# A change to a kernel

A Trainium2 kernel in raw Bass. Each change is traced through the code before it is run; then its result is given, and at the end why.

## The inputs

From the reference program:

~~~python
kernel_name = 'mk_metaformer_d1_conv_nchw256_r4_5e6be4'
~~~

The reference program's inputs, by name, type and shape:

~~~text
x: float32 [8, 64, 16, 16]
L0_conv_w_qkv: float32 [192, 64]
L0_conv_w_dw: float32 [192, 1, 5, 5]
L0_conv_w_pw: float32 [24, 8, 8]
L0_conv_w_proj: float32 [64, 128]
L0_conv_bn_gamma: float32 [64]
L0_conv_bn_beta: float32 [64]
L0_conv_bn_mean: float32 [64]
L0_conv_bn_var: float32 [64]
L0_ffn_Wg: float32 [64, 8]
L0_ffn_bg: float32 [8]
L0_ffn_W1: float32 [8, 64, 256]
L0_ffn_b1: float32 [8, 256]
L0_ffn_W2: float32 [8, 256, 64]
L0_ffn_b2: float32 [8, 64]
~~~

## The kernel

This version passes the check below. Parts that the changes do not touch are left out, as marked.

~~~python
from contextlib import ExitStack
import concourse.bass as bass
from concourse import mybir
import numpy as np
F32 = mybir.dt.float32
F32R = mybir.dt.float32r
ALU = mybir.AluOpType
ACT = mybir.ActivationFunctionType
AX = mybir.AxisListType
B, C, H, W = 8, 64, 16, 16
N = H * W
G, I = 24, 8
QKV = G * I
DY = DX = 5
PAD = DY // 2
HEADS = 16
HD = HEADS * I
HH = HD // 2
KW = HH + 1
NW = HD + HEADS
E, HID, KC = 8, 256, 2
PAIRS = B // 2
TILES = 4
PT = TILES * 128
LN_C_EPS, LN_T_EPS, BN_EPS, ATT_EPS = 1e-6, 1e-5, 1e-5, 1e-15
C_CENTER, C_ONES = 0, 128
C_IDENT = C_ONES + 2
C_HEAD = C_IDENT + 128
C_PAR = C_HEAD + HEADS
C_IOTA = C_PAR + 2
C_END = C_IOTA + E
SELW = (2 * W - 1) * I
LOW = 64
def constants():
    c = np.zeros((128, C_END), np.float32)
    p = np.arange(128)
    half = p // C
    same = half[:, None] == half[None, :]
    c[:, C_CENTER:C_CENTER + 128] = np.eye(128) - same / C
    c[:, C_ONES:C_ONES + 2] = (half[:, None] == np.arange(2)) / C
    c[:, C_IDENT:C_IDENT + 128] = np.eye(128)
    c[:, C_HEAD:C_HEAD + HEADS] = (p // I)[:, None] == np.arange(HEADS)
    c[:, C_PAR:C_PAR + 2] = ((p // H) % 2)[:, None] == np.arange(2)
    c[:, C_IOTA:C_IOTA + E] = np.arange(E)
    s = np.zeros((DX, I, 2 * W - 1, I), np.float32)
    for dx in range(DX):
        for i in range(I):
            s[dx, i, dx - PAD + W - 1, i] = 1
    both = np.zeros((LOW + DX * I, SELW), np.float32)
    both[0:DX * I] = both[LOW:] = s.reshape(DX * I, SELW)
    return c, both
def build(nc, x, w_qkv, w_dw, w_pw, w_proj, vectors, wg, w1, b1, w2, b2, consts, select, out):
    ctx = ExitStack()
    with ctx:
        def sb(name, shape, dt=F32):
            return ctx.enter_context(nc.sbuf_tensor(name, shape, dt))
        def sem(name):
            return ctx.enter_context(nc.semaphore(name))
        X = sb("X", [128, 4 * N])
        CST = sb("CST", [128, C_END])
        SELF = sb("SELF", [LOW + DX * I, SELW])
        WDF = sb("WDF", [LOW + DX * I, G * DY])
        PW = sb("PW", [128, G, I])
        WQ = sb("WQ", [128, QKV])
        WQC = sb("WQC", [128, QKV])
        WARM = sb("WARM", [128, 128])
        WP = sb("WP", [128, C])
        VEC = sb("VEC", [128, 4 * C + E])
        WG = sb("WG", [128, E])
# ... lines 70 to 73 left out
        INV = sb("INV", [128, 2, C])
        BIAS = sb("BIAS", [128, C])
        HALF = sb("HALF", [128, C])
        EULER = sb("EULER", [128, 16])
        EPS1 = sb("EPS1", [128, 1])
        WPS = sb("WPS", [128, 2, C])
        WPM = sb("WPM", [128, 1])
        SEL = sb("SEL", [LOW + DX * I, SELW], F32R)
        WD = sb("WD", [LOW + DX * I, G * DY], F32R)
        WGS = sb("WGS", [128, 2, E], F32R)
        WT = sb("WT", [2 * E, 2, N])
        W1H, W1L = sb("W1H", [128, E * HID], F32R), sb("W1L", [128, E * HID], F32R)
        RS = sb("RS", [128, G, DY, W])
        BAND = sb("BAND", [128, G * DY * 128])
        XP = sb("XP", [128, 4 * N])
        SQ = sb("SQ", [128, 4 * N])
        DEV1 = sb("DEV1", [128, 16])
        NWT = sb("NWT", [128, 3, 16])
        R1 = sb("R1", [128, 8, 2])
        MS = sb("MS", [128, 16, 3 * HD])
        QP = sb("QP", [128, G, H * B])
        XB = sb("XB", [128, 2, 16, C])
        XBM = sb("XBM", [128, 16])
        SQ2 = sb("SQ2", [128, 2, TILES, C + 1])
        KR = sb("KR", [128, PAIRS, 4, HD])
        VM = sb("VM", [128, PAIRS, 2, 4, 2, KW])
        KV = sb("KV", [128, 2, 2, NW])
        DEN = sb("DEN", [128, 2, TILES, HEADS])
        SM = sb("SM", [128, PAIRS, 2, TILES])
        XS = sb("XS", [128, PAIRS, PT], F32R)
        PLACE = sb("PLACE", [128, 16, E], mybir.dt.uint32)
        GAP = sb("GAP", [128, 5, 16])
        WDN = sb("WDN", [128, PAIRS, 2, 2, E])
        band = BAND[:, :].rearrange("p (g d m) -> p g d m", g=G, d=DY)
        taken = [0]
        def late(*dims):
            first = taken[0]
            taken[0] += int(np.prod(dims))
            assert taken[0] <= G * DY * 128
            names = " ".join("abcde"[:len(dims)])
            return BAND[:, first:taken[0]].rearrange(f"p ({names}) -> p {names}", **dict(zip("abcde", dims)))
        HRING, IN_MS = 16, 12
        hidden_more = late(HRING - IN_MS, PT)
        QT = late(2, 2, N)
        ATT = late(2, TILES, HD)
        ATTT = late(2, PT)
        X2 = late(8, 2, C)
        XC2 = late(2, TILES, C)
        XN = late(2, TILES, C)
        XHL = late(2, TILES, 2, C)
        LOGITS = late(16, E)
        LARGEST = late(16, E)
        ONEHOT = late(2, 16, E)
        WB = late(2, E, N)
        def hidden(n):
            slot = n % HRING
            return MS[:, :, :].rearrange("p j c -> p (j c)")[:, PT * slot:PT * slot + PT] if slot < IN_MS \
                else hidden_more[:, slot - IN_MS, :]
        outs = XP[:, :].rearrange("p (s n) -> p s n", s=PAIRS)
        WY = SQ[:, PT:PT + 2 * N].rearrange("p (k n) -> p k n", k=2)
        CEN = CST[:, C_CENTER:C_CENTER + 128]
        ONES = CST[:, C_ONES:C_ONES + 2]
        IDT = CST[:, C_IDENT:C_IDENT + 128]
        PAR = CST[:, C_PAR:C_PAR + 2]
        PS = ctx.enter_context(nc.psum_tensor("PS", [128, 8, 512], F32))
        PARTS = 2
        OF_PART = PAIRS // PARTS
        SOFTMAX_PARTS = slice(0, OF_PART * TILES), slice(OF_PART * TILES, PAIRS * TILES)
        CENTER_BANKS, WQC_BANK, VAR_BANK, WARM_BANK = (0, 1), 2, 6, 7
        WARM_UPS = 6
        RS_BANKS = (3, 4, 5, 7)
        XT_BANKS = (3, 4)
        QKV_BANKS = (0, 1), (2, 6), (3, 4), (5, 7)
        SCALED_V, SCALED_S = 8, 8
        ON_POOL = 2
        CONV_RING = (5, 6, 7, 0)
        LAST_Q_BANK = 1
        CHAIN_BANK = (6, 0, 2, 4)
        H_FEW, H_MANY, FEW = (6, 7), (0, 1, 6, 7), 4
        Y_BANKS, LAST_Y_BANKS = (2, 3, 4), (2, 3, 4, 5, 0, 1, 6, 7)
        TOKEN_BANK = 5
        GATE_BANKS = 1, 4
        QUAD = 4
        x_in, centre_in = [sem("x_in_0"), sem("x_in_1")], sem("centre_in")
        cst_in, sel_in, pw_in, wq_in = sem("cst_in"), sem("sel_in"), sem("pw_in"), sem("wq_in")
        vec_in, w1_in, w2_in = sem("vec_in"), sem("w1_in"), sem("w2_in")
        b1_in, b2_in, wp_in = sem("b1_in"), sem("b2_in"), sem("wp_in")
        warm_set = sem("warm_set")
        pads_set = sem("pads_set")
        sel_high, wd_split = sem("sel_high"), sem("wd_split")
        rs_ready, rs_copied, rs_copied_v = sem("rs_ready"), sem("rs_copied"), sem("rs_copied_v")
        centred, sq_ready = sem("centred"), sem("sq_ready")
        wqc_ready, wqc_copied, xp_ready = sem("wqc_ready"), sem("wqc_copied"), sem("xp_ready")
        var_ready, dev1_ready, r1_ready = sem("var_ready"), sem("dev1_ready"), sem("r1_ready")
        qkv_ready, scaled_v, scaled_s = sem("qkv_ready"), sem("scaled_v"), sem("scaled_s")
        qp_first, qp_ready = sem("qp_first"), sem("qp_ready")
# ... lines 170 to 180 left out
        A_KV, A_NUM, A_ATTT, A_XT = 1, 2, 3, 4
        B_QT, B_NUM, B_PROJ = 1, 2, 3
# ... lines 183 to 186 left out
        h_ready, gelu_done, w2_done, y_read = sem("h_ready"), sem("gelu_done"), sem("w2_done"), sem("y_read")
        out_ready, stored, added = sem("out_ready"), sem("stored"), sem("added")
        v_chain = sem("v_chain")
        def by_pixel(t):
            return t.rearrange("p (t q r) -> p r q t", q=4, r=4)
        def pair_tokens(t, k):
            return t[:, 512 * k:512 * k + 512].rearrange("p (r q t) -> p r q t", q=4, r=4)
        def qkv_heads(j, h):
            pair, xr = divmod(j, 4)
            return (MS[:, 4 * (2 * h + pair) + xr, 0:3 * HD].rearrange("p (q h i) -> p h q i", q=3, i=I)[:, 0:8],
                    PS[:, QKV_BANKS[j // 2][h], QKV * (j % 2):QKV * (j % 2) + QKV]
                    .rearrange("p (h q i) -> p h q i", q=3, i=I))
        def head(h):
            return MS[:, :, :].rearrange("p j (q h i) -> p h q j i", q=3, i=I)[:, h]
        def h_bank(n):
            return H_FEW[n % 2] if n < FEW else H_MANY[n % 4]
        def h_before(n):
            return max((m for m in range(n) if h_bank(m) == h_bank(n)), default=None)
        def quarter_rs(k):
            return (RS[:, :, :, 4 * k:4 * k + 4].rearrange("p g d x -> p (g d) x"),
                    PS[:, RS_BANKS[k], 0:480].rearrange("p (x m) -> p m x", x=4))
        def masked_v(s, half, b):
            return (VM[:, s, half, :, b, 0:HH], MS[:, 4 * s:4 * s + 4, 2 * HD + HH * half:2 * HD + HH * half + HH],
                    PAR[:, b:b + 1])
        def y_part(s, e):
            bank, at = (LAST_Y_BANKS[e], 0) if s == PAIRS - 1 else (Y_BANKS[(E * s + e) // 2 % 3], N * (e % 2))
            return bank, at, at + N
        def band_factors(g):
            return (band[:, g].rearrange("p d (x o) -> p (d x) o", o=I),
                    RS[:, g].rearrange("p d x -> p (d x)").unsqueeze(2).broadcast_to([128, DY * W, I]),
                    PW[:, g, :].unsqueeze(1).broadcast_to([128, DY * W, I]))
        spread = nc.dram_tensor("spread_dram", (PAIRS, 2 * E, N), F32, kind="Internal").ap()
        block = ctx.enter_context(nc.Block())
        @block.sync
        def _(sp):
            sp.dma_start(X[:, 0:2 * N], x[:, 0:2 * N]).then_inc(x_in[0], 16)
            sp.dma_start(X[:, 2 * N:4 * N], x[:, 2 * N:4 * N]).then_inc(x_in[1], 16)
            for h in range(2):
                sp.dma_start(WQ[C * h:C * h + C, :], w_qkv).then_inc(wq_in, 16)
            sp.dma_start(PW[:, :, :].rearrange("p g o -> p (g o)"),
                         w_pw.unsqueeze(0).broadcast_to([W, I, QKV])).then_inc(pw_in, 16)
            sp.dma_start(CST[:, C_IDENT:C_END], consts[:, C_IDENT:C_END]).then_inc(cst_in, 16)
            sp.dma_start(VEC[:, :], vectors.unsqueeze(0).broadcast_to([128, 4 * C + E])).then_inc(vec_in, 16)
            sp.dma_start(WP[:, :], w_proj).then_inc(wp_in, 16)
            for h in range(2):
                sp.dma_start(WG[C * h:C * h + C, :], wg).then_inc(w1_in, 16)
                sp.dma_start(W1[C * h:C * h + C, :].rearrange("c (e n) -> c e n", e=E),
                             w1.rearrange("e c n -> c e n")).then_inc(w1_in, 16)
            sp.dma_start(W2[:, :, :].rearrange("p k c -> p (k c)"), w2).then_inc(w2_in, 16)
            sp.dma_start(B1[:, :], b1).then_inc(b1_in, 16)
            for h in range(2):
                sp.dma_start(B2[C * h:C * h + C, :], b2).then_inc(b2_in, 16)
            def spread_weights(s):
                sp.wait_ge(wt_read, s + 1)
                sp.dma_start(spread[s], WT[:, s % 2, :]).then_inc(wt_out, 16)
                sp.wait_ge(wt_out, 16 * (s + 1))
                if s >= 2:
                    sp.wait_ge(y_read, E * (s - 1))
                for quad in range(2):
                    for b in range(2):
                        rows = slice(E * b + QUAD * quad, E * b + QUAD * quad + QUAD)
                        sp.dma_start(WB[C * b:C * b + C, s % 2, QUAD * quad:QUAD * quad + QUAD, :],
                                     spread[s, rows, :].unsqueeze(0).broadcast_to([C, QUAD, N]))\
                            .then_inc(wb_in[s % 2][quad], 16)
            def store(s):
                sp.wait_ge(out_ready, s + 1)
                sp.dma_start(out[2 * s:2 * s + 2].rearrange("b c y x -> (b c) (y x)"), outs[:, s, :]).then_inc(stored, 16)
            spread_weights(0)
            spread_weights(1)
            store(0)
            spread_weights(2)
            store(1)
            spread_weights(3)
            store(2)
            store(3)
            sp.wait_ge(stored, 16 * PAIRS)
        @block.gpsimd
        def _(pool):
            pool.memset(WARM[:, :], 0.0).then_inc(warm_set, 1)
            pool.memset(EPS1[:, :], LN_C_EPS).then_inc(pads_set, 1)
            pool.memset(HALF[:, :], -0.5).then_inc(pads_set, 1)
            pool.memset(EULER[:, :], float(np.e)).then_inc(pads_set, 1)
            pool.memset(SQ2[:, :, :, C:C + 1], LN_T_EPS).then_inc(pads_set, 1)
            pool.memset(KV[:, :, :, :], 0.0).then_inc(pads_set, 1)
            pool.wait_ge(pads_set, 5)
            pool.wait_ge(cst_in, 16)
            pool.tensor_copy(VM[:, :, :, :, :, HH].rearrange("p s h r b -> p (s h r) b"),
                             PAR.unsqueeze(1).broadcast_to([128, 8 * PAIRS, 2])).then_inc(ones_set, 1)
            pool.wait_ge(rs_copied, 3)
            pool.wait_ge(rs_copied_v, 1)
            pool.wait_ge(pw_in, 16)
            for g in range(ON_POOL):
                pool.tensor_tensor(*band_factors(g), ALU.mult).then_inc(band_p, 1)
            pool.wait_ge(vec_in, 16)
            pool.tensor_scalar(INV[:, 0, :], VEC[:, 3 * C:4 * C], BN_EPS, None, ALU.add).then_inc(bn_guarded, 1)
            pool.wait_ge(bn_guarded, 1)
            pool.tensor_tensor(INV[:, 1, 0:C // 2], INV[:, 0, 0:C // 2], HALF[:, 0:C // 2], ALU.pow).then_inc(inv_ready, 1)
            pool.tensor_tensor(INV[:, 1, C // 2:C], INV[:, 0, C // 2:C], HALF[:, C // 2:C], ALU.pow).then_inc(inv_ready, 1)
            def deviation(s):
                pool.wait_ge(v2_ready, s + 1)
                pool.tensor_tensor(SM[:, s, 1, :], SM[:, s, 0, :], HALF[:, 0:TILES], ALU.pow).then_inc(r2_ready, 1)
            def exponential(part):
                tiles = SOFTMAX_PARTS[part]
                pool.wait_ge(gap_ready, part + 1)
                pool.tensor_tensor(GAP[:, 1, tiles], EULER[:, tiles], GAP[:, 0, tiles], ALU.pow).then_inc(exp_ready, 1)
            deviation(0)
            deviation(1)
            deviation(2)
            exponential(0)
            deviation(3)
            exponential(1)
            s = PAIRS - 1
            pool.wait_ge(tokens_read, PAIRS)
            for e in range(E - 1):
                pool.wait_ge(y_read, E * s + e + 1)
                if e >= 1:
                    pool.wait_ge(added, e)
                pool.tensor_tensor(outs[:, s, :], outs[:, s, :], WY[:, e % 2, :], ALU.add).then_inc(added, 1)
        @block.scalar
        def _(act):
            act.dma_start(CST[:, 0:C_IDENT], consts[:, 0:C_IDENT]).then_inc(centre_in, 16)
            act.dma_start(WDF[:, :], w_dw).then_inc(sel_in, 16)
            act.dma_start(SELF[:, :], select).then_inc(sel_in, 16)
            act.preload_act_table(ACT.Sqrt)
            act.wait_ge(sel_in, 32)
            act.activation(SEL[:, :], SELF[:, :], ACT.Copy).then_inc(sel_high, 1)
            for k in range(2):
                act.wait_ge(centred, k + 1)
                act.activation(pair_tokens(SQ, k), by_pixel(PS[:, CENTER_BANKS[k], :]), ACT.Square).then_inc(sq_ready, 1)
            def scale_qkv(j, h):
                act.wait_ge(qkv_ready, j // 2 + 1)
                to, of = qkv_heads(j, h)
                act.activation(to, of, ACT.Copy, scale=R1[:, j, h:h + 1]).then_inc(scaled_s, 1)
            def copy_rs(k):
                act.wait_ge(rs_ready, k + 1)
                act.activation(*quarter_rs(k), ACT.Copy).then_inc(rs_copied, 1)
            copy_rs(0)
            act.wait_ge(var_ready, 1)
            act.wait_ge(pads_set, 5)
            act.activation(DEV1[:, :], PS[:, VAR_BANK, 0:16], ACT.Sqrt, bias=EPS1[:, :]).then_inc(dev1_ready, 1)
            copy_rs(1)
            copy_rs(2)
            act.wait_ge(r1_ready, 1)
            for j in range(SCALED_S):
                scale_qkv(j, 1)
            def bands(g):
                for o in range(I):
                    i = act.activation(band[:, g].rearrange("p d (x o) -> p o (d x)", o=I)[:, o],
                                       RS[:, g].rearrange("p d x -> p (d x)"), ACT.Copy, scale=PW[:, g, o:o + 1])
                i.then_inc(band_s, 1)
            def split_high():
                act.preload_act_table(ACT.Gelu)
                act.wait_ge(w1_in, 64)
                act.activation(W1H[:, :], W1[:, :], ACT.Copy).then_inc(w_high, 1)
                act.activation(WGS[:, 0, :], WG[:, :], ACT.Copy).then_inc(w_high, 1)
            def relu_k(s, half):
                act.activation(KR[:, s, :, HH * half:HH * half + HH],
                               MS[:, 4 * s:4 * s + 4, HD + HH * half:HD + HH * half + HH], ACT.Relu).then_inc(k_ready, 1)
            def first_heads(s):
                relu_k(s, 0)
                for b in range(2):
                    to, of, one = masked_v(s, 0, b)
                    act.activation(to, of, ACT.Copy, scale=one)
            act.wait_ge(rs_copied, 3)
            act.wait_ge(rs_copied_v, 1)
            act.wait_ge(pw_in, 16)
            bands(2)
            bands(5)
            bands(8)
            act.wait_ge(scaled_v, SCALED_V)
            act.wait_ge(scaled_s, SCALED_S)
            act.wait_ge(cst_in, 16)
            first_heads(0)
            bands(11)
# ... lines 361 to 379 left out
            def copy_attt(s):
                act.wait_ge(a_filled[s], A_ATTT)
                if s >= 2:
                    act.wait_ge(b_filled[s - 2], B_PROJ)
                act.activation(ATTT[:, s % 2, :], PS[:, CHAIN_BANK[s], :], ACT.Copy).then_inc(a_read[s], 1)
            def square_xc(s):
                act.wait_ge(sq2_wanted, s + 1)
                if s >= 2:
                    act.wait_ge(v2_ready, s - 1)
                act.activation(SQ2[:, s % 2, :, 0:C], XC2[:, s % 2], ACT.Square, scale=C ** -0.5).then_inc(sq2_ready, 1)
            def high(s):
                act.wait_ge(xn_ready, s + 1)
                if s >= 2:
                    act.wait_ge(a_filled[s - 2], A_XT)
                act.activation(XHL[:, s % 2, :, 0, :].bitcast(F32R), XN[:, s % 2], ACT.Copy).then_inc(hi_ready, 1)
            def copy_xs(s):
                act.wait_ge(a_filled[s], A_XT)
                act.activation(XS[:, s, :], PS[:, CHAIN_BANK[s], :], ACT.Copy).then_inc(a_read[s], 1)
            def read_tokens(s):
                act.wait_ge(turned, s + 1)
                if s >= 2:
                    act.wait_ge(wt_out, 16 * (s - 1))
                act.activation(WT[:, s % 2, :], PS[0:2 * E, TOKEN_BANK, N:2 * N], ACT.Copy).then_inc(wt_read, 1)
                act.activation(outs[:, s, :], PS[:, TOKEN_BANK, 0:N], ACT.Copy).then_inc(tokens_read, 1)
            def gelu(s, e):
                for k in range(KC * e, KC * e + KC):
                    n = KC * E * s + k
                    act.wait_ge(h_ready, n + 1)
                    if n >= HRING:
                        act.wait_ge(w2_done, (n - HRING) // KC + 1)
                    act.activation(hidden(n), PS[:, h_bank(n), :], ACT.Gelu, bias=B1[:, k:k + 1]).then_inc(gelu_done, 1)
            act.wait_ge(b1_in, 16)
            def second_heads(s):
                relu_k(s, 1)
                if s >= 1:
                    for b in range(2):
                        to, of, one = masked_v(s, 1, b)
                        act.activation(to, of, ACT.Copy, scale=one).then_inc(v_more, 1)
# ... lines 418 to 461 left out
        def _(dve):
            chain = [0]
            def link(i):
                chain[0] += 1
                i.then_inc(v_chain, 1)
                dve.wait_ge(v_chain, chain[0])
            def bands(g):
                dve.tensor_tensor(*band_factors(g), ALU.mult).then_inc(band_v, 1)
            for k in range(2):
                dve.wait_ge(x_in[k], 16)
                dve.tensor_copy(pair_tokens(XP, k), by_pixel(X[:, 512 * k:512 * k + 512])).then_inc(xp_ready, 1)
            dve.wait_ge(sel_in, 32)
            link(dve.tensor_copy(WD[:, :], WDF[:, :]))
            dve.tensor_tensor(WD[LOW:LOW + DX * I, :], WDF[LOW:LOW + DX * I, :], WD[LOW:LOW + DX * I, :].bitcast(F32),
                              ALU.subtract).then_inc(wd_split, 1)
            dve.wait_ge(wqc_ready, 1)
            dve.tensor_copy(WQC[:, :], PS[:, WQC_BANK, 0:QKV]).then_inc(wqc_copied, 1)
            dve.wait_ge(dev1_ready, 1)
            link(dve.reciprocal(NWT[:, 0, :], DEV1[:, :]))
            link(dve.scalar_tensor_tensor(out=NWT[:, 1, :], in0=PS[:, VAR_BANK, 0:16], scalar=LN_C_EPS, in1=NWT[:, 0, :],
                                          op0=ALU.add, op1=ALU.mult))
            link(dve.scalar_tensor_tensor(out=NWT[:, 2, :], in0=NWT[:, 1, :], scalar=-0.5, in1=NWT[:, 0, :],
                                          op0=ALU.mult, op1=ALU.mult))
            dve.scalar_tensor_tensor(out=R1[:, :, :].rearrange("p j h -> p (j h)"), in0=NWT[:, 2, :], scalar=1.5,
                                     in1=NWT[:, 0, :], op0=ALU.add, op1=ALU.mult).then_inc(r1_ready, 1)
            dve.wait_ge(r1_ready, 1)
            def scale_qkv(j):
                dve.wait_ge(qkv_ready, j // 2 + 1)
                to, of = qkv_heads(j, 0)
                dve.tensor_scalar(to, of, R1[:, j, 0:1], None, ALU.mult).then_inc(scaled_v, 1)
            def copy_rs(k):
                dve.wait_ge(rs_ready, k + 1)
                dve.tensor_copy(*quarter_rs(k)).then_inc(rs_copied_v, 1)
            copy_rs(3)
            for j in range(SCALED_V):
                scale_qkv(j)
            dve.wait_ge(scaled_v, SCALED_V)
# ... lines 499 to 501 left out
            def move_head(h):
                dve.wait_ge(conv_ready, h + 1)
                of = PS[:, CONV_RING[h % 4], 0:3 * 128].rearrange("p (q y b) -> p q b y", q=3, b=B)
                if h < 7:
                    dve.transpose(head(8 + h), of).then_inc(conv_moved, 1)
                else:
                    dve.transpose(head(8 + h)[:, 1:3], of[:, 1:3]).then_inc(conv_moved, 1)
            def move_last_q():
                dve.wait_ge(conv_ready, 9)
                dve.transpose(head(15)[:, 0], PS[:, LAST_Q_BANK, 0:128].rearrange("p (y b) -> p b y", b=B))\
                    .then_inc(conv_moved, 1)
            for h in range(8):
# ... lines 514 to 516 left out
                else:
                    dve.transpose(qp[:, 3 * h:3 * h + 3], head(h)).then_inc(qp_ready, 1)
                if h == 1:
                    dve.wait_ge(rs_copied, 3)
                    dve.wait_ge(rs_copied_v, 1)
                    dve.wait_ge(pw_in, 16)
                if h > 0:
                    bands(3 * h)
# ... lines 525 to 527 left out
                if h == 5:
# ... lines 529 to 536 left out
                    dve.scalar_tensor_tensor(out=WPS[:, 1, :], in0=WPM[:, :].broadcast_to([128, C]), scalar=-1.0 / C,
                                             in1=WPS[:, 0, :], op0=ALU.mult, op1=ALU.add).then_inc(wps_ready, 1)
                if h == 6:
                    for k in range(2):
# ... lines 541 to 555 left out
            def read_kv(s):
# ... lines 557 to 566 left out
                dve.tensor_tensor(KV[:, s % 2, :, HD:NW], kv[:, :, HH:KW].broadcast_to([128, 2, HEADS]),
                                  own.broadcast_to([128, 2, HEADS]), ALU.mult).then_inc(a_read[s], 1)
            def attend(s):
                dve.wait_ge(a_filled[s], A_NUM)
# ... lines 571 to 595 left out
            def variance(s):
                dve.wait_ge(sq2_ready, s + 1)
                dve.tensor_reduce(SM[:, s, 0, :], SQ2[:, s % 2], AX.X, ALU.add).then_inc(v2_ready, 1)
            def scale(s):
                dve.wait_ge(r2_ready, s + 1)
                dve.wait_ge(sq2_wanted, s + 1)
                if s >= 2:
                    dve.wait_ge(xh_ready, s - 1)
                dve.tensor_tensor(XN[:, s % 2], XC2[:, s % 2],
                                  SM[:, s, 1, :].unsqueeze(2).broadcast_to([128, TILES, C]), ALU.mult).then_inc(xn_ready, 1)
            def low(s):
                dve.wait_ge(xn_ready, s + 1)
                dve.wait_ge(hi_ready, s + 1)
                dve.tensor_tensor(XHL[:, s % 2, :, 1, :].bitcast(F32R), XN[:, s % 2], XHL[:, s % 2, :, 0, :],
                                  ALU.subtract).then_inc(xh_ready, 1)
# ... lines 611 to 641 left out
                def wide(v):
                    return v.unsqueeze(2).broadcast_to([128, tiles.stop - tiles.start, E])
# ... lines 644 to 658 left out
                def weigh(e):
                    bank, at, end = y_part(s, e)
                    dve.scalar_tensor_tensor(out=WY[:, e % 2, :], in0=PS[:, bank, at:end],
                                             scalar=B2[:, e:e + 1], in1=WB[:, s % 2, e, :], op0=ALU.add, op1=ALU.mult)\
                        .then_inc(y_read, 1)
# ... lines 664 to 685 left out
            def split_low(part):
                cols = slice(E * HID // 2 * part, E * HID // 2 * (part + 1))
                dve.tensor_tensor(W1L[:, cols], W1[:, cols], W1H[:, cols].bitcast(F32), ALU.subtract).then_inc(w_low, 1)
            for b in range(2):
                dve.tensor_scalar(*masked_v(0, 1, b), None, ALU.mult).then_inc(v_ready, 1)
            move_last_q()
            dve.wait_ge(w_high, 2)
            split_low(0)
            read_kv(0)
            split_low(1)
            dve.tensor_tensor(WGS[:, 1, :], WG[:, :], WGS[:, 0, :].bitcast(F32), ALU.subtract).then_inc(w_low, 1)
            read_kv(1)
            attend(0)
# ... lines 699 to 733 left out
        def _(pe):
            def mm(bank, cols, lhsT, rhs, start, stop, parts=128):
                return pe.matmul(PS[0:parts, bank, cols[0]:cols[1]], lhsT, rhs, start=start, stop=stop)
            pe.wait_ge(warm_set, 1)
            for _ in range(WARM_UPS):
                mm(WARM_BANK, (0, 128), WARM[:, :], WARM[:, :], True, True)
            pe.wait_ge(centre_in, 16)
            for k in range(2):
                pe.wait_ge(x_in[k], 16)
                mm(CENTER_BANKS[k], (0, 512), CEN, X[:, 512 * k:512 * k + 512], True, True).then_inc(centred, 1)
            pe.wait_ge(wq_in, 32)
            mm(WQC_BANK, (0, QKV), CEN, WQ[:, :], True, True).then_inc(wqc_ready, 1)
            def variance_of(k):
                pe.wait_ge(sq_ready, k + 1)
                for j in range(4 * k, 4 * k + 4):
                    i = mm(VAR_BANK, (2 * j, 2 * j + 2), SQ[:, 128 * j:128 * j + 128], ONES, True, True)
                if k == 1:
                    i.then_inc(var_ready, 1)
            def rs(k):
                pe.wait_ge(sel_high, 1)
                pe.wait_ge(wd_split, 1)
                for j in range(4):
                    xo = 4 * k + j
                    i = mm(RS_BANKS[k], (120 * j, 120 * j + 120), SEL[:, (W - 1 - xo) * I:(W - 1 - xo) * I + 128],
                           WD[:, :], True, True)
                i.then_inc(rs_ready, 1)
            def qkv(jp):
                for j in (2 * jp, 2 * jp + 1):
                    for h in (0, 1) if j % 2 == 0 else (1, 0):
                        rows = slice(C * h, C * h + C)
                        i = mm(QKV_BANKS[jp][h], (QKV * (j % 2), QKV * (j % 2) + QKV),
                               XP[rows, 128 * j:128 * j + 128], WQC[rows, :], True, True)
                i.then_inc(qkv_ready, 1)
            rs(0)
            variance_of(0)
            variance_of(1)
            rs(1)
            rs(2)
            rs(3)
            pe.wait_ge(wqc_copied, 1)
            pe.wait_ge(xp_ready, 2)
            qkv(0)
            pe.wait_ge(r1_ready, 1)
            qkv(1)
            pe.wait_ge(rs_copied, 2)
            qkv(2)
            pe.wait_ge(rs_copied, 3)
            pe.wait_ge(rs_copied_v, 1)
            qkv(3)
            pe.wait_ge(cst_in, 16)
            pe.wait_ge(scaled_v, 6)
            pe.wait_ge(scaled_s, 6)
            for t in range(8):
                i = pe.transpose(PS[:, XT_BANKS[t // 4], 128 * (t % 4):128 * (t % 4) + 128],
                                 X[:, 128 * t:128 * t + 128], IDT)
                if t % 4 == 3:
                    i.then_inc(xt_ready, 1)
            pe.wait_ge(scaled_v, SCALED_V)
# ... lines 792 to 814 left out
            def kv(s):
                pe.wait_ge(k_ready, PAIRS + s + 1)
                if s == 0:
                    pe.wait_ge(v_ready, 2)
# ... lines 819 to 826 left out
                i.then_inc(a_filled[s], 1)
            def qt(s):
                for r in range(4):
                    i = pe.transpose(PS[:, CHAIN_BANK[s] + 1, 128 * r:128 * r + 128], MS[:, 4 * s + r, 0:HD], IDT)
                i.then_inc(b_filled[s], 1)
            def num(s):
                pe.wait_ge(a_read[s], A_KV)
                pe.wait_ge(b_read[s], B_QT)
                for t in range(TILES):
                    i = mm(CHAIN_BANK[s] + t // 2, (NW * (t % 2), NW * (t % 2) + NW),
                           QT[:, s % 2, t // 2, 128 * (t % 2):128 * (t % 2) + 128], KV[:, s % 2, t // 2, :], True, True)
                    if t == 1:
                        i.then_inc(a_filled[s], 1)
                i.then_inc(b_filled[s], 1)
            def attt(s):
                pe.wait_ge(a_read[s], A_NUM)
                pe.wait_ge(b_read[s], B_NUM)
                for t in range(TILES):
                    i = pe.transpose(PS[:, CHAIN_BANK[s], 128 * t:128 * t + 128], ATT[:, s % 2, t, :], IDT)
                i.then_inc(a_filled[s], 1)
            def proj(s):
                pe.wait_ge(a_read[s], A_ATTT)
                pe.wait_ge(wps_ready, 1)
                for t in range(TILES):
                    i = mm(CHAIN_BANK[s] + 1, (128 * t, 128 * t + 128), ATTT[:, s % 2, 128 * t:128 * t + 128],
                           WPS[:, :, :].rearrange("p k c -> p (k c)"), True, True)
                i.then_inc(b_filled[s], 1)
            def xt(s):
                pe.wait_ge(xh_ready, s + 1)
                for t in range(TILES):
                    i = pe.transpose(PS[:, CHAIN_BANK[s], 128 * t:128 * t + 128],
                                     XHL[:, s % 2, t].rearrange("p k c -> p (k c)"), IDT)
                i.then_inc(a_filled[s], 1)
            def gate(part):
                pairs = range(OF_PART * part, OF_PART * (part + 1))
                for s in pairs:
                    pe.wait_ge(a_read[s], A_XT)
                pe.wait_ge(w_low, 3)
                if part == 0:
                    pe.wait_ge(b_read[1], B_PROJ)
                for s in pairs:
                    for t in range(TILES):
                        at = 2 * E * (TILES * (s - pairs[0]) + t)
                        i = mm(GATE_BANKS[part], (at, at + 2 * E), XS[:, s, 128 * t:128 * t + 128],
                               WGS[:, :, :].rearrange("p k e -> p (k e)"), True, True)
                i.then_inc(gate_ready, 1)
            def tokens(s):
                if s == 0:
                    pe.wait_ge(b_read[PAIRS - 1], B_PROJ)
                else:
                    pe.wait_ge(tokens_read, s)
                pe.wait_ge(wdn_ready, 2 * (s // OF_PART) + 2)
                for half in range(2):
                    pe.transpose(PS[0:2 * E, TOKEN_BANK, N + 128 * half:N + 128 * half + 128],
                                 WDN[:, s, half].rearrange("p b e -> p (b e)"), IDT)
                for half in range(2):
                    i = pe.transpose(PS[:, TOKEN_BANK, 128 * half:128 * half + 128],
                                     X2[:, 2 * s + half].rearrange("p b c -> p (b c)"), IDT)
                i.then_inc(turned, 1)
            def first_layer(s, e):
                pe.wait_ge(a_read[s], A_XT)
                if s == e == 0:
                    pe.wait_ge(b_read[0], B_PROJ)
                    pe.wait_ge(w_low, 3)
                for k in range(KC * e, KC * e + KC):
                    n = KC * E * s + k
                    if h_bank(n) == GATE_BANKS[0] and n < 2 * FEW:
                        pe.wait_ge(gate_read, 1)
                    if h_before(n) is not None:
                        pe.wait_ge(gelu_done, h_before(n) + 1)
                    elif h_bank(n) == 0:
                        pe.wait_ge(a_read[1], A_XT)
                    for m, w in enumerate((W1H, W1L)):
                        i = mm(h_bank(n), (0, PT), w[:, 128 * k:128 * k + 128], XS[:, s, :], m == 0, m == 1)
                    i.then_inc(h_ready, 1)
            def second_layer(s, e):
                pe.wait_ge(gelu_done, KC * (E * s + e) + KC)
                bank, at, end = y_part(s, e)
                if s == PAIRS - 1:
                    if bank in Y_BANKS:
                        pe.wait_ge(y_read, E * s - 4 + 2 * Y_BANKS.index(bank))
                    elif bank == TOKEN_BANK:
                        pe.wait_ge(tokens_read, PAIRS)
                    else:
                        pe.wait_ge(gelu_done, KC * E * PAIRS - 4 + H_MANY.index(bank) + 1)
                elif E * s + e >= 6:
                    pe.wait_ge(y_read, E * s + 2 * (e // 2) - 4)
# ... lines 914 to 991 left out
def kernel(x, L0_conv_w_qkv, L0_conv_w_dw, L0_conv_w_pw, L0_conv_w_proj, L0_conv_bn_gamma, L0_conv_bn_beta,
# ... lines 993 to 995 left out
    def a(v):
        return np.asarray(v)
    consts, select = constants()
    w_dw = a(L0_conv_w_dw).reshape(G, I, DY, DX).transpose(3, 1, 0, 2).reshape(DX * I, G * DY)
# ... lines 1000 to 1017 left out
    args = [nc.dram_tensor(k, v.shape, mybir.dt.from_np(v.dtype), kind="ExternalInput").ap() for k, v in arrays.items()]
    args.append(nc.dram_tensor("out_0_dram", (B, C, H, W), F32, kind="ExternalOutput").ap())
# ... lines 1020 to 1023 left out
~~~

## The check

Each version is built for the chip and then run in the instruction-level simulator with its race detector on. The run must end, and the outputs must be finite and agree with the reference within bounds. A version can fail by a data race, a semaphore race, a deadlock, NaN or inf, wrong values, a read of memory that it has not written, or a refusal by the build. The simulator fills memory that was never written with NaN and refuses most reads of bytes that still belong to an earlier tile.

## Change 1, to the kernel above

~~~diff
--- before.py
+++ after.py
@@ -23,9 +23,7 @@
 TILES = 4
 PT = TILES * 128
 LN_C_EPS, LN_T_EPS, BN_EPS, ATT_EPS = 1e-6, 1e-5, 1e-5, 1e-15
-C_CENTER, C_ONES = 0, 128
-C_IDENT = C_ONES + 2
-C_HEAD = C_IDENT + 128
+C_HEAD = 0
 C_PAR = C_HEAD + HEADS
 C_IOTA = C_PAR + 2
 C_END = C_IOTA + E
@@ -34,11 +32,6 @@
 def constants():
     c = np.zeros((128, C_END), np.float32)
     p = np.arange(128)
-    half = p // C
-    same = half[:, None] == half[None, :]
-    c[:, C_CENTER:C_CENTER + 128] = np.eye(128) - same / C
-    c[:, C_ONES:C_ONES + 2] = (half[:, None] == np.arange(2)) / C
-    c[:, C_IDENT:C_IDENT + 128] = np.eye(128)
     c[:, C_HEAD:C_HEAD + HEADS] = (p // I)[:, None] == np.arange(HEADS)
     c[:, C_PAR:C_PAR + 2] = ((p // H) % 2)[:, None] == np.arange(2)
     c[:, C_IOTA:C_IOTA + E] = np.arange(E)
@@ -57,6 +50,8 @@
         def sem(name):
             return ctx.enter_context(nc.semaphore(name))
         X = sb("X", [128, 4 * N])
+        CEN = sb("CEN", [128, 128])
+        IDT = sb("IDT", [128, 128])
         CST = sb("CST", [128, C_END])
         SELF = sb("SELF", [LOW + DX * I, SELW])
         WDF = sb("WDF", [LOW + DX * I, G * DY])
@@ -86,7 +81,9 @@
         RS = sb("RS", [128, G, DY, W])
         BAND = sb("BAND", [128, G * DY * 128])
         XP = sb("XP", [128, 4 * N])
-        SQ = sb("SQ", [128, 4 * N])
+        WY = sb("WY", [128, 2, N])
+        STATS = sb("STATS", [128, 16, 6])
+        VAR1 = sb("VAR1", [128, 4, 16])
         DEV1 = sb("DEV1", [128, 16])
         NWT = sb("NWT", [128, 3, 16])
         R1 = sb("R1", [128, 8, 2])
@@ -130,16 +127,12 @@
             return MS[:, :, :].rearrange("p j c -> p (j c)")[:, PT * slot:PT * slot + PT] if slot < IN_MS \
                 else hidden_more[:, slot - IN_MS, :]
         outs = XP[:, :].rearrange("p (s n) -> p s n", s=PAIRS)
-        WY = SQ[:, PT:PT + 2 * N].rearrange("p (k n) -> p k n", k=2)
-        CEN = CST[:, C_CENTER:C_CENTER + 128]
-        ONES = CST[:, C_ONES:C_ONES + 2]
-        IDT = CST[:, C_IDENT:C_IDENT + 128]
         PAR = CST[:, C_PAR:C_PAR + 2]
         PS = ctx.enter_context(nc.psum_tensor("PS", [128, 8, 512], F32))
         PARTS = 2
         OF_PART = PAIRS // PARTS
         SOFTMAX_PARTS = slice(0, OF_PART * TILES), slice(OF_PART * TILES, PAIRS * TILES)
-        CENTER_BANKS, WQC_BANK, VAR_BANK, WARM_BANK = (0, 1), 2, 6, 7
+        STATS_BANKS, WQC_BANK, WARM_BANK = (0, 1, 6, 2), 7, 7
         WARM_UPS = 6
         RS_BANKS = (3, 4, 5, 7)
         XT_BANKS = (3, 4)
@@ -154,16 +147,18 @@
         TOKEN_BANK = 5
         GATE_BANKS = 1, 4
         QUAD = 4
-        x_in, centre_in = [sem("x_in_0"), sem("x_in_1")], sem("centre_in")
+        x_in, dw_in = [sem("x_in_0"), sem("x_in_1")], sem("dw_in")
         cst_in, sel_in, pw_in, wq_in = sem("cst_in"), sem("sel_in"), sem("pw_in"), sem("wq_in")
+        ones_made, ident_made, centre_made = sem("ones_made"), sem("ident_made"), sem("centre_made")
         vec_in, w1_in, w2_in = sem("vec_in"), sem("w1_in"), sem("w2_in")
         b1_in, b2_in, wp_in = sem("b1_in"), sem("b2_in"), sem("wp_in")
         warm_set = sem("warm_set")
         pads_set = sem("pads_set")
         sel_high, wd_split = sem("sel_high"), sem("wd_split")
-        rs_ready, rs_copied, rs_copied_v = sem("rs_ready"), sem("rs_copied"), sem("rs_copied_v")
-        centred, sq_ready = sem("centred"), sem("sq_ready")
-        wqc_ready, wqc_copied, xp_ready = sem("wqc_ready"), sem("wqc_copied"), sem("xp_ready")
+        rs_ready, rs_copied = sem("rs_ready"), sem("rs_copied")
+        tokens_up, stats_done = sem("tokens_up"), sem("stats_done")
+        wqc_ready, wqc_copied = sem("wqc_ready"), sem("wqc_copied")
+        xp_v, xp_s = sem("xp_v"), sem("xp_s")
         var_ready, dev1_ready, r1_ready = sem("var_ready"), sem("dev1_ready"), sem("r1_ready")
         qkv_ready, scaled_v, scaled_s = sem("qkv_ready"), sem("scaled_v"), sem("scaled_s")
         qp_first, qp_ready = sem("qp_first"), sem("qp_ready")
@@ -187,10 +182,12 @@
         h_ready, gelu_done, w2_done, y_read = sem("h_ready"), sem("gelu_done"), sem("w2_done"), sem("y_read")
         out_ready, stored, added = sem("out_ready"), sem("stored"), sem("added")
         v_chain = sem("v_chain")
-        def by_pixel(t):
-            return t.rearrange("p (t q r) -> p r q t", q=4, r=4)
-        def pair_tokens(t, k):
-            return t[:, 512 * k:512 * k + 512].rearrange("p (r q t) -> p r q t", q=4, r=4)
+        def in_token_order(k, part):
+            pixels = slice(2 * part, 2 * part + 2)
+            return (XP[:, 512 * k:512 * k + 512].rearrange("p (r q t) -> p r q t", q=4, r=4)[:, pixels],
+                    X[:, 512 * k:512 * k + 512].rearrange("p (t q r) -> p r q t", q=4, r=4)[:, pixels])
+        def pixel(j, rows):
+            return XP[rows, 128 * j:128 * j + 128]
         def qkv_heads(j, h):
             pair, xr = divmod(j, 4)
             return (MS[:, 4 * (2 * h + pair) + xr, 0:3 * HD].rearrange("p (q h i) -> p h q i", q=3, i=I)[:, 0:8],
@@ -225,7 +222,7 @@
                 sp.dma_start(WQ[C * h:C * h + C, :], w_qkv).then_inc(wq_in, 16)
             sp.dma_start(PW[:, :, :].rearrange("p g o -> p (g o)"),
                          w_pw.unsqueeze(0).broadcast_to([W, I, QKV])).then_inc(pw_in, 16)
-            sp.dma_start(CST[:, C_IDENT:C_END], consts[:, C_IDENT:C_END]).then_inc(cst_in, 16)
+            sp.dma_start(CST[:, :], consts).then_inc(cst_in, 16)
             sp.dma_start(VEC[:, :], vectors.unsqueeze(0).broadcast_to([128, 4 * C + E])).then_inc(vec_in, 16)
             sp.dma_start(WP[:, :], w_proj).then_inc(wp_in, 16)
             for h in range(2):
@@ -263,6 +260,18 @@
         @block.gpsimd
         def _(pool):
             pool.memset(WARM[:, :], 0.0).then_inc(warm_set, 1)
+            pool.memset(IDT[:, :], 1.0).then_inc(ones_made, 1)
+            pool.wait_ge(ones_made, 1)
+            pool.affine_select(out=IDT[:, :], in_=IDT[:, :], pattern=[[1, 128]], compare_op=ALU.is_equal, fill=0.0,
+                               base=0, channel_multiplier=-1).then_inc(ident_made, 1)
+            pool.memset(CEN[:, :], 0.0).then_inc(ones_made, 1)
+            pool.wait_ge(ones_made, 2)
+            for h in range(2):
+                same = slice(C * h, C * h + C)
+                pool.memset(CEN[same, same], -1.0 / C).then_inc(ones_made, 1)
+            pool.wait_ge(ones_made, 4)
+            pool.affine_select(out=CEN[:, :], in_=CEN[:, :], pattern=[[1, 128]], compare_op=ALU.not_equal,
+                               fill=1.0 - 1.0 / C, base=0, channel_multiplier=-1).then_inc(centre_made, 1)
             pool.memset(EPS1[:, :], LN_C_EPS).then_inc(pads_set, 1)
             pool.memset(HALF[:, :], -0.5).then_inc(pads_set, 1)
             pool.memset(EULER[:, :], float(np.e)).then_inc(pads_set, 1)
@@ -272,8 +281,7 @@
             pool.wait_ge(cst_in, 16)
             pool.tensor_copy(VM[:, :, :, :, :, HH].rearrange("p s h r b -> p (s h r) b"),
                              PAR.unsqueeze(1).broadcast_to([128, 8 * PAIRS, 2])).then_inc(ones_set, 1)
-            pool.wait_ge(rs_copied, 3)
-            pool.wait_ge(rs_copied_v, 1)
+            pool.wait_ge(rs_copied, 4)
             pool.wait_ge(pw_in, 16)
             for g in range(ON_POOL):
                 pool.tensor_tensor(*band_factors(g), ALU.mult).then_inc(band_p, 1)
@@ -304,15 +312,15 @@
                 pool.tensor_tensor(outs[:, s, :], outs[:, s, :], WY[:, e % 2, :], ALU.add).then_inc(added, 1)
         @block.scalar
         def _(act):
-            act.dma_start(CST[:, 0:C_IDENT], consts[:, 0:C_IDENT]).then_inc(centre_in, 16)
-            act.dma_start(WDF[:, :], w_dw).then_inc(sel_in, 16)
+            act.dma_start(WDF[:, :], w_dw).then_inc(dw_in, 16)
             act.dma_start(SELF[:, :], select).then_inc(sel_in, 16)
             act.preload_act_table(ACT.Sqrt)
-            act.wait_ge(sel_in, 32)
+            act.wait_ge(x_in[0], 16)
+            act.activation(*in_token_order(0, 1), ACT.Copy).then_inc(xp_s, 1)
+            act.wait_ge(sel_in, 16)
             act.activation(SEL[:, :], SELF[:, :], ACT.Copy).then_inc(sel_high, 1)
-            for k in range(2):
-                act.wait_ge(centred, k + 1)
-                act.activation(pair_tokens(SQ, k), by_pixel(PS[:, CENTER_BANKS[k], :]), ACT.Square).then_inc(sq_ready, 1)
+            act.wait_ge(x_in[1], 16)
+            act.activation(*in_token_order(1, 1), ACT.Copy).then_inc(xp_s, 1)
             def scale_qkv(j, h):
                 act.wait_ge(qkv_ready, j // 2 + 1)
                 to, of = qkv_heads(j, h)
@@ -321,11 +329,14 @@
                 act.wait_ge(rs_ready, k + 1)
                 act.activation(*quarter_rs(k), ACT.Copy).then_inc(rs_copied, 1)
             copy_rs(0)
+            act.wait_ge(wqc_ready, 1)
+            act.activation(WQC[:, :], PS[:, WQC_BANK, 0:QKV], ACT.Copy).then_inc(wqc_copied, 1)
+            copy_rs(1)
             act.wait_ge(var_ready, 1)
             act.wait_ge(pads_set, 5)
-            act.activation(DEV1[:, :], PS[:, VAR_BANK, 0:16], ACT.Sqrt, bias=EPS1[:, :]).then_inc(dev1_ready, 1)
-            copy_rs(1)
+            act.activation(DEV1[:, :], VAR1[:, 3, :], ACT.Sqrt, bias=EPS1[:, :]).then_inc(dev1_ready, 1)
             copy_rs(2)
+            copy_rs(3)
             act.wait_ge(r1_ready, 1)
             for j in range(SCALED_S):
                 scale_qkv(j, 1)
@@ -347,8 +358,7 @@
                 for b in range(2):
                     to, of, one = masked_v(s, 0, b)
                     act.activation(to, of, ACT.Copy, scale=one)
-            act.wait_ge(rs_copied, 3)
-            act.wait_ge(rs_copied_v, 1)
+            act.wait_ge(rs_copied, 4)
             act.wait_ge(pw_in, 16)
             bands(2)
             bands(5)
@@ -467,18 +477,34 @@
                 dve.wait_ge(v_chain, chain[0])
             def bands(g):
                 dve.tensor_tensor(*band_factors(g), ALU.mult).then_inc(band_v, 1)
-            for k in range(2):
+            def order_tokens(k):
                 dve.wait_ge(x_in[k], 16)
-                dve.tensor_copy(pair_tokens(XP, k), by_pixel(X[:, 512 * k:512 * k + 512])).then_inc(xp_ready, 1)
-            dve.wait_ge(sel_in, 32)
+                dve.tensor_copy(*in_token_order(k, 0)).then_inc(xp_v, 1)
+            def statistics(k):
+                for jp in (2 * k, 2 * k + 1):
+                    dve.wait_ge(tokens_up, jp + 1)
+                    for n in range(4):
+                        i = dve.bn_stats(STATS[:, 4 * jp + n, :], PS[:, STATS_BANKS[jp], C * n:C * n + C])
+                i.then_inc(stats_done, 1)
+            order_tokens(0)
+            dve.wait_ge(dw_in, 16)
             link(dve.tensor_copy(WD[:, :], WDF[:, :]))
             dve.tensor_tensor(WD[LOW:LOW + DX * I, :], WDF[LOW:LOW + DX * I, :], WD[LOW:LOW + DX * I, :].bitcast(F32),
                               ALU.subtract).then_inc(wd_split, 1)
-            dve.wait_ge(wqc_ready, 1)
-            dve.tensor_copy(WQC[:, :], PS[:, WQC_BANK, 0:QKV]).then_inc(wqc_copied, 1)
+            statistics(0)
+            order_tokens(1)
+            statistics(1)
+            dve.wait_ge(stats_done, 2)
+            dve.tensor_tensor(VAR1[:, 0, :], STATS[:, :, 1], STATS[:, :, 4], ALU.subtract)
+            link(dve.tensor_tensor(VAR1[:, 1, :], STATS[:, :, 2], STATS[:, :, 5], ALU.add))
+            link(dve.scalar_tensor_tensor(out=VAR1[:, 2, :], in0=VAR1[:, 0, :], scalar=0.25, in1=VAR1[:, 0, :],
+                                          op0=ALU.mult, op1=ALU.mult))
+            dve.scalar_tensor_tensor(out=VAR1[:, 3, :], in0=VAR1[:, 1, :], scalar=1.0 / C, in1=VAR1[:, 2, :],
+                                     op0=ALU.mult, op1=ALU.add).then_inc(var_ready, 1)
+            dve.wait_ge(var_ready, 1)
             dve.wait_ge(dev1_ready, 1)
             link(dve.reciprocal(NWT[:, 0, :], DEV1[:, :]))
-            link(dve.scalar_tensor_tensor(out=NWT[:, 1, :], in0=PS[:, VAR_BANK, 0:16], scalar=LN_C_EPS, in1=NWT[:, 0, :],
+            link(dve.scalar_tensor_tensor(out=NWT[:, 1, :], in0=VAR1[:, 3, :], scalar=LN_C_EPS, in1=NWT[:, 0, :],
                                           op0=ALU.add, op1=ALU.mult))
             link(dve.scalar_tensor_tensor(out=NWT[:, 2, :], in0=NWT[:, 1, :], scalar=-0.5, in1=NWT[:, 0, :],
                                           op0=ALU.mult, op1=ALU.mult))
@@ -489,10 +515,6 @@
                 dve.wait_ge(qkv_ready, j // 2 + 1)
                 to, of = qkv_heads(j, 0)
                 dve.tensor_scalar(to, of, R1[:, j, 0:1], None, ALU.mult).then_inc(scaled_v, 1)
-            def copy_rs(k):
-                dve.wait_ge(rs_ready, k + 1)
-                dve.tensor_copy(*quarter_rs(k)).then_inc(rs_copied_v, 1)
-            copy_rs(3)
             for j in range(SCALED_V):
                 scale_qkv(j)
             dve.wait_ge(scaled_v, SCALED_V)
@@ -517,8 +539,7 @@
                 else:
                     dve.transpose(qp[:, 3 * h:3 * h + 3], head(h)).then_inc(qp_ready, 1)
                 if h == 1:
-                    dve.wait_ge(rs_copied, 3)
-                    dve.wait_ge(rs_copied_v, 1)
+                    dve.wait_ge(rs_copied, 4)
                     dve.wait_ge(pw_in, 16)
                 if h > 0:
                     bands(3 * h)
@@ -737,18 +758,18 @@
             pe.wait_ge(warm_set, 1)
             for _ in range(WARM_UPS):
                 mm(WARM_BANK, (0, 128), WARM[:, :], WARM[:, :], True, True)
-            pe.wait_ge(centre_in, 16)
-            for k in range(2):
-                pe.wait_ge(x_in[k], 16)
-                mm(CENTER_BANKS[k], (0, 512), CEN, X[:, 512 * k:512 * k + 512], True, True).then_inc(centred, 1)
-            pe.wait_ge(wq_in, 32)
-            mm(WQC_BANK, (0, QKV), CEN, WQ[:, :], True, True).then_inc(wqc_ready, 1)
-            def variance_of(k):
-                pe.wait_ge(sq_ready, k + 1)
+            def turn_tokens(k):
+                pe.wait_ge(xp_v, k + 1)
+                pe.wait_ge(xp_s, k + 1)
                 for j in range(4 * k, 4 * k + 4):
-                    i = mm(VAR_BANK, (2 * j, 2 * j + 2), SQ[:, 128 * j:128 * j + 128], ONES, True, True)
-                if k == 1:
-                    i.then_inc(var_ready, 1)
+                    i = pe.transpose(PS[:, STATS_BANKS[j // 2], 128 * (j % 2):128 * (j % 2) + 128],
+                                     pixel(j, slice(0, 128)), IDT[:, :])
+                    if j % 2 == 1:
+                        i.then_inc(tokens_up, 1)
+            def centre_weights():
+                pe.wait_ge(centre_made, 1)
+                pe.wait_ge(wq_in, 32)
+                mm(WQC_BANK, (0, QKV), CEN[:, :], WQ[:, :], True, True).then_inc(wqc_ready, 1)
             def rs(k):
                 pe.wait_ge(sel_high, 1)
                 pe.wait_ge(wd_split, 1)
@@ -762,30 +783,29 @@
                     for h in (0, 1) if j % 2 == 0 else (1, 0):
                         rows = slice(C * h, C * h + C)
                         i = mm(QKV_BANKS[jp][h], (QKV * (j % 2), QKV * (j % 2) + QKV),
-                               XP[rows, 128 * j:128 * j + 128], WQC[rows, :], True, True)
+                               pixel(j, rows), WQC[rows, :], True, True)
                 i.then_inc(qkv_ready, 1)
+            pe.wait_ge(ident_made, 1)
+            turn_tokens(0)
             rs(0)
-            variance_of(0)
-            variance_of(1)
+            turn_tokens(1)
+            centre_weights()
             rs(1)
             rs(2)
+            pe.wait_ge(wqc_copied, 1)
             rs(3)
-            pe.wait_ge(wqc_copied, 1)
-            pe.wait_ge(xp_ready, 2)
+            pe.wait_ge(stats_done, 2)
             qkv(0)
-            pe.wait_ge(r1_ready, 1)
             qkv(1)
-            pe.wait_ge(rs_copied, 2)
+            pe.wait_ge(rs_copied, 3)
             qkv(2)
-            pe.wait_ge(rs_copied, 3)
-            pe.wait_ge(rs_copied_v, 1)
+            pe.wait_ge(rs_copied, 4)
             qkv(3)
-            pe.wait_ge(cst_in, 16)
             pe.wait_ge(scaled_v, 6)
             pe.wait_ge(scaled_s, 6)
             for t in range(8):
                 i = pe.transpose(PS[:, XT_BANKS[t // 4], 128 * (t % 4):128 * (t % 4) + 128],
-                                 X[:, 128 * t:128 * t + 128], IDT)
+                                 X[:, 128 * t:128 * t + 128], IDT[:, :])
                 if t % 4 == 3:
                     i.then_inc(xt_ready, 1)
             pe.wait_ge(scaled_v, SCALED_V)
@@ -827,7 +847,7 @@
                 i.then_inc(a_filled[s], 1)
             def qt(s):
                 for r in range(4):
-                    i = pe.transpose(PS[:, CHAIN_BANK[s] + 1, 128 * r:128 * r + 128], MS[:, 4 * s + r, 0:HD], IDT)
+                    i = pe.transpose(PS[:, CHAIN_BANK[s] + 1, 128 * r:128 * r + 128], MS[:, 4 * s + r, 0:HD], IDT[:, :])
                 i.then_inc(b_filled[s], 1)
             def num(s):
                 pe.wait_ge(a_read[s], A_KV)
@@ -842,7 +862,7 @@
                 pe.wait_ge(a_read[s], A_NUM)
                 pe.wait_ge(b_read[s], B_NUM)
                 for t in range(TILES):
-                    i = pe.transpose(PS[:, CHAIN_BANK[s], 128 * t:128 * t + 128], ATT[:, s % 2, t, :], IDT)
+                    i = pe.transpose(PS[:, CHAIN_BANK[s], 128 * t:128 * t + 128], ATT[:, s % 2, t, :], IDT[:, :])
                 i.then_inc(a_filled[s], 1)
             def proj(s):
                 pe.wait_ge(a_read[s], A_ATTT)
@@ -855,7 +875,7 @@
                 pe.wait_ge(xh_ready, s + 1)
                 for t in range(TILES):
                     i = pe.transpose(PS[:, CHAIN_BANK[s], 128 * t:128 * t + 128],
-                                     XHL[:, s % 2, t].rearrange("p k c -> p (k c)"), IDT)
+                                     XHL[:, s % 2, t].rearrange("p k c -> p (k c)"), IDT[:, :])
                 i.then_inc(a_filled[s], 1)
             def gate(part):
                 pairs = range(OF_PART * part, OF_PART * (part + 1))
@@ -878,10 +898,10 @@
                 pe.wait_ge(wdn_ready, 2 * (s // OF_PART) + 2)
                 for half in range(2):
                     pe.transpose(PS[0:2 * E, TOKEN_BANK, N + 128 * half:N + 128 * half + 128],
-                                 WDN[:, s, half].rearrange("p b e -> p (b e)"), IDT)
+                                 WDN[:, s, half].rearrange("p b e -> p (b e)"), IDT[:, :])
                 for half in range(2):
                     i = pe.transpose(PS[:, TOKEN_BANK, 128 * half:128 * half + 128],
-                                     X2[:, 2 * s + half].rearrange("p b c -> p (b c)"), IDT)
+                                     X2[:, 2 * s + half].rearrange("p b c -> p (b c)"), IDT[:, :])
                 i.then_inc(turned, 1)
             def first_layer(s, e):
                 pe.wait_ge(a_read[s], A_XT)
~~~

### Trace

1. The diff, hunk by hunk.
- Constants: `C_CENTER`, `C_ONES`, `C_IDENT` go; `C_HEAD = 0`, so `C_PAR`=16, `C_IOTA`=18, `C_END`=26.
- Buffers: new `CEN`, `IDT`, `WY`, `STATS`, `VAR1`; `SQ` and its views go.
- Banks: `STATS_BANKS` (0,1,6,2), `WQC_BANK` 2→7; `VAR_BANK` and `CENTER_BANKS` go.
- Semaphores: `dw_in`, `ones_made`, `ident_made`, `centre_made`, `tokens_up`, `stats_done`, `xp_v`, `xp_s` come; `centre_in`, `rs_copied_v`, `centred`, `sq_ready`, `xp_ready` go.
- Helpers `in_token_order` and `pixel` replace `by_pixel` and `pair_tokens`.
- sync: one DMA for all of `CST`.
- gpsimd: builds `IDT` and `CEN`; waits `rs_copied` 4.
- scalar: half the reorder, the `WQC` copy, all four `copy_rs`, `DEV1` from `VAR1`.
- vector: other half of the reorder, `bn_stats`, variance arithmetic; `copy_rs(3)` goes.
- PE: `turn_tokens`, `centre_weights`, new order and waits; `cst_in` and `r1_ready` waits go; `IDT[:, :]` in transposes.

2. Space per partition: +512 +512 (`CEN`, `IDT`), `CST` 284→26 columns −1032, `SQ` −4096, `WY` +2048, `STATS` 16·6·4 = +384, `VAR1` 4·16·4 = +256. Net −1416 bytes. In `constants()`, `half` and `same` fed only the deleted columns; the 26 columns match `CST`.

3. Do `IDT` and `CEN` come out right? `IDT` is set to 1, `ones_made` reaches 1 and is waited for, then `affine_select` keeps where i − p equals 0 and fills 0 elsewhere: the identity. `CEN` is zeroed (`ones_made` 2, waited), then the squares [0:64,0:64] and [64:128,64:128] get −1/64 (4, waited), then entries with i − p not equal to 0 stay and the diagonal becomes 1 − 1/64. That is `np.eye(128) - same / C`. Each threshold equals the count of all increments issued before it, so no other increment can satisfy it early. The Trainium skill warns that Pool cores are not ordered by program order; these waits cover that. It does not state the compare ops of `affine_select`.

4. Token reorder. `part` 0 on the vector engine writes r in 0..1, `part` 1 on the scalar engine r in 2..3, of 512 columns with r outermost; for k=0 that is columns 0–255 and 256–511, for k=1 512–767 and 768–1023. The writes are disjoint. The index map is the old one, sliced. Access patterns have partition plus three free dims (2,4,32). Each waits `x_in[k]`.

5. Does `turn_tokens` read finished data? It waits `xp_v` k+1, `xp_s` k+1 and `ident_made` once. j=0,1 go to bank 0 (columns 0–127, 128–255), j=2,3 to bank 1, j=4,5 to 6, j=6,7 to 2. `tokens_up` counts to 4, once per bank. `statistics` waits jp+1, so the vector engine reads bank 0 while the PE writes bank 1; there is no bank conflict. Transposes are fp32 to fp32, each complete alone.

6. Is the variance the same quantity? Partitions after the transpose are tokens, columns are half·64 + channel. Chunk n of jp sits at index 4·jp+n = 2j+h, the old `VAR_BANK` column, and `R1` flattens the same way. With six entries (count, mean, sum of squared deviations for even and odd elements), variance = (M2e+M2o)/64 + (me−mo)²/4. `VAR1` rows compute exactly that: 0.25·d·d and (1/C)·sum + it. The Trainium skill does not say the `bn_stats` layout; the formula uses fields 1, 2, 4, 5 consistently with the usual one.

7. Vector read-after-write. The first `tensor_tensor` to `VAR1[:, 0, :]` carries no increment. Can its reader see stale bytes? The next instruction is linked, its completion is waited for, and only then does `scalar_tensor_tensor` read row 0. The skill page on VectorE names strict FIFO, and says that a semaphore or one intervening op removes the stale read; both are here. Row 2 is linked before row 3; row 3 signals `var_ready`, waited for by both vector and scalar. `STATS` is guarded by `wait_ge(stats_done, 2)`, whose second increment is on the sixteenth `bn_stats`. All inputs start at partition 0, so the two-quadrant hang does not apply.

8. Bank 7: warm-ups, then `centre_weights` (columns 0–191), both PE. The scalar engine copies after `wqc_ready`; `rs(3)` writes bank 7 after `wqc_copied`. Closed.

9. Bank reuse by `qkv`. qkv(0) uses 0,1 and qkv(1) uses 2,6: `stats_done` 2 covers all four readers, hence no need for the `r1_ready` wait that protected `VAR_BANK`. qkv(2) uses 3,4: `rs_copied` 3 covers quarters 0–2. qkv(3) uses 5,7: 4 covers both, since all quarters are copied in order by one engine. `WQC` and `XP` were already waited for. Readers of `RS` on gpsimd, scalar and vector wait 4.

10. Deadlock. Scalar: reorder 0, `SEL`, reorder 1, quarter 0, `WQC`, quarter 1, `var_ready`, `DEV1`, quarters 2, 3, `r1_ready`. PE: turn 0 (`xp_v` 1, `xp_s` 1), rs(0) (`sel_high`, `wd_split`, which precedes `statistics(0)`), turn 1 (`xp_v` 2, after `statistics(0)`, which needs only `tokens_up` 2), centre, rs(1), rs(2), `wqc_copied` (needs only rs(0) and centre), rs(3), qkv. The vector engine reaches `var_ready` after `tokens_up` 4, and `dev1_ready` after `var_ready` and quarter 1. Every wait points backwards; no cycle.

11. Inputs under changed semaphores. `WDF` signals `dw_in` 16 and `SELF` `sel_in` 16, each with one matching waiter. The PE no longer waits `x_in` itself before transposing `X`: `xp_v` 2 follows the vector engine's waits on both. `wq_in` 32 remains.

12. The PE's `cst_in` wait is gone; was it ordering `CST` for the vector engine too? `IDT` is no longer in `CST`, so the PE is fine. Scalar waits `cst_in` before `first_heads(0)`, gpsimd before `VM`. The vector engine reads `PAR` in `masked_v(0, 1, b)`, late, after the head loop. Scalar `bands(11)` is issued after its `cst_in` wait, and group 11 feeds head 3's convolution, whose result `move_head(3)` must await through `conv_ready`. The convolution's own waits and any direct vector wait are in left-out lines; printed lines show no unordered read.

13. `WY` no longer aliases `SQ`; its writer `weigh` and reader gpsimd keep `y_read`. Whether a left-out line still names `SQ` or a bare `IDT` cannot be seen. All printed uses are converted.

14. Weighing. No fault is established. The riskiest new access is the PE overwriting banks 0, 1, 2 and 6 after `bn_stats`, closed by `pe.wait_ge(stats_done, 2)`; next is bank 7, closed by `pe.wait_ge(wqc_copied, 1)` before `rs(3)`. Residual doubt lies in the vector engine's `CST` ordering and the `bn_stats` layout. The forecast is a pass.

Verdict before the run: it passes the check (chance of passing: 85 in 100).

### Result

The version passed the check. It also gave the right result on a Trainium2 chip.

## Why change 1 passed

A near version was refused by the build:

~~~text
AssertionError: matmul: the stationary operand (lhsT) lowers to [[1024, 128], [4, 4], [16, 32]], which must be a [K, M] pattern with exactly one free dimension (got 3 dims including the partition dim); slice or rearrange lhsT so its free dims merge (the compiler back end: "RHS AP can only have one free dimension")
  line 1024, in kernel: build(nc, *args)
  line 741, in build: @block.tensor
  line 773, in _: turn_tokens(0)
  line 751, in turn_tokens: pe.transpose(PS[:, STATS_BANKS[k], 128 * (j % 4):128 * (j % 4) + 128],
~~~

From that version to this one (the hunks that bear on the fault; 3 others are left out):

~~~diff
--- before.py
+++ after.py
@@ -81,5 +81,5 @@
         RS = sb("RS", [128, G, DY, W])
         BAND = sb("BAND", [128, G * DY * 128])
-        OUTS = sb("OUTS", [128, 4 * N])
+        XP = sb("XP", [128, 4 * N])
         WY = sb("WY", [128, 2, N])
         STATS = sb("STATS", [128, 16, 6])
@@ -159,4 +159,5 @@
         tokens_up, stats_done = sem("tokens_up"), sem("stats_done")
         wqc_ready, wqc_copied = sem("wqc_ready"), sem("wqc_copied")
+        xp_v, xp_s = sem("xp_v"), sem("xp_s")
         var_ready, dev1_ready, r1_ready = sem("var_ready"), sem("dev1_ready"), sem("r1_ready")
         qkv_ready, scaled_v, scaled_s = sem("qkv_ready"), sem("scaled_v"), sem("scaled_s")
@@ -182,6 +183,10 @@
         out_ready, stored, added = sem("out_ready"), sem("stored"), sem("added")
         v_chain = sem("v_chain")
+        def in_token_order(k, part):
+            pixels = slice(2 * part, 2 * part + 2)
+            return (XP[:, 512 * k:512 * k + 512].rearrange("p (r q t) -> p r q t", q=4, r=4)[:, pixels],
+                    X[:, 512 * k:512 * k + 512].rearrange("p (t q r) -> p r q t", q=4, r=4)[:, pixels])
         def pixel(j, rows):
-            return X[rows, 512 * (j // 4):512 * (j // 4) + 512].rearrange("p (t q r) -> p r q t", q=4, r=4)[:, j % 4]
+            return XP[rows, 128 * j:128 * j + 128]
         def qkv_heads(j, h):
             pair, xr = divmod(j, 4)
@@ -311,6 +316,10 @@
             act.dma_start(SELF[:, :], select).then_inc(sel_in, 16)
             act.preload_act_table(ACT.Sqrt)
+            act.wait_ge(x_in[0], 16)
+            act.activation(*in_token_order(0, 1), ACT.Copy).then_inc(xp_s, 1)
             act.wait_ge(sel_in, 16)
             act.activation(SEL[:, :], SELF[:, :], ACT.Copy).then_inc(sel_high, 1)
+            act.wait_ge(x_in[1], 16)
+            act.activation(*in_token_order(1, 1), ACT.Copy).then_inc(xp_s, 1)
             def scale_qkv(j, h):
                 act.wait_ge(qkv_ready, j // 2 + 1)
@@ -469,11 +478,14 @@
             def bands(g):
                 dve.tensor_tensor(*band_factors(g), ALU.mult).then_inc(band_v, 1)
+            def order_tokens(k):
+                dve.wait_ge(x_in[k], 16)
+                dve.tensor_copy(*in_token_order(k, 0)).then_inc(xp_v, 1)
             def statistics(k):
-                for j in range(4 * k, 4 * k + 4):
-                    dve.wait_ge(tokens_up, j + 1)
-                    for h in range(2):
-                        at = 128 * (j % 4) + C * h
-                        i = dve.bn_stats(STATS[:, 2 * j + h, :], PS[:, STATS_BANKS[k], at:at + C])
+                for jp in (2 * k, 2 * k + 1):
+                    dve.wait_ge(tokens_up, jp + 1)
+                    for n in range(4):
+                        i = dve.bn_stats(STATS[:, 4 * jp + n, :], PS[:, STATS_BANKS[jp], C * n:C * n + C])
                 i.then_inc(stats_done, 1)
+            order_tokens(0)
             dve.wait_ge(dw_in, 16)
             link(dve.tensor_copy(WD[:, :], WDF[:, :]))
@@ -481,4 +493,5 @@
                               ALU.subtract).then_inc(wd_split, 1)
             statistics(0)
+            order_tokens(1)
             statistics(1)
             dve.wait_ge(stats_done, 2)
@@ -747,8 +760,11 @@
                 mm(WARM_BANK, (0, 128), WARM[:, :], WARM[:, :], True, True)
             def turn_tokens(k):
-                pe.wait_ge(x_in[k], 16)
+                pe.wait_ge(xp_v, k + 1)
+                pe.wait_ge(xp_s, k + 1)
                 for j in range(4 * k, 4 * k + 4):
-                    pe.transpose(PS[:, STATS_BANKS[k], 128 * (j % 4):128 * (j % 4) + 128],
-                                 pixel(j, slice(0, 128)), IDT[:, :]).then_inc(tokens_up, 1)
+                    i = pe.transpose(PS[:, STATS_BANKS[j // 2], 128 * (j % 2):128 * (j % 2) + 128],
+                                     pixel(j, slice(0, 128)), IDT[:, :])
+                    if j % 2 == 1:
+                        i.then_inc(tokens_up, 1)
             def centre_weights():
                 pe.wait_ge(centre_made, 1)
~~~

The easiest place to break was the stationary operand of the new transposes. `pixel` now returns `XP[rows, 128 * j:128 * j + 128]`, which is 128 adjacent columns in each partition: exactly one free dimension. The rule comes from the message: lhsT must be a [K, M] pattern with exactly one free dimension. `pe.transpose` passes its data as that operand.

The near version had no reordered copy. Its `pixel` cut `X` with `rearrange("p (t q r) -> p r q t", q=4, r=4)[:, j % 4]`, giving q with step 4, count 4 and t with step 16, count 32. Those are the `[4, 4], [16, 32]` of the message. They do not merge, since 4 × 4 = 16 is the step of t while q lies outside it, so the build refused at `turn_tokens(0)`.

Here `in_token_order` leaves that strided reading to the scalar and vector engines, which write `XP` in token order. The cost is a new dependency. The two engines write columns 0–255 and 256–511 for k=0, 512–767 and 768–1023 for k=1. `pe.wait_ge(xp_v, k + 1)` and `pe.wait_ge(xp_s, k + 1)` hold each group of four transposes until both halves are written. The run passed, and so did the chip.

The trace in hindsight. The forecast was right. Steps 4 and 5 decided it: disjoint halves of `XP`, and both semaphores waited for before the transposes. They never put the one-free-dimension question to the stationary operand, which is what the near version failed on.

Step 7 is false in one place: "The skill page on VectorE names strict FIFO". The TensorE and PSUM pages say that; the VectorE page gives the semaphore or one intervening op, and both stand in the code. The −1416 bytes of step 2 recount correctly.

Step 6 guessed the `bn_stats` layout; the correct outputs support it. Step 12 rested on left-out lines for the vector engine's reading of `CST`, and step 13 for leftover names; the build and the race-checked run raised nothing there.

To carry over. When a reordered read moves into a PE transpose or matmul, write out the stationary operand's steps and counts and check that they merge to one free dimension. If a copy is added to make them merge, check that the PE waits for every engine that writes a part of it.
